# A change to a kernel

A Trainium2 kernel in raw Bass. Each change is traced through the code before it is run; then its result is given, and at the end why.

## The inputs

The reference program's inputs, by name, type and shape:

~~~text
x: float32 [1250, 512]
src: int32 [41250]
dst: int32 [41250]
edge_attr_8: float32 [41250, 8]
L0_gnn_ln_g: float32 [512]
L0_gnn_ln_b: float32 [512]
L0_gnn_Wq: float32 [512, 512]
L0_gnn_bq: float32 [512]
L0_gnn_Wk: float32 [512, 512]
L0_gnn_bk: float32 [512]
L0_gnn_Wv: float32 [512, 512]
L0_gnn_bv: float32 [512]
L0_gnn_W1: float32 [512, 512]
L0_gnn_b1: float32 [512]
L0_gnn_W2: float32 [512, 512]
L0_gnn_b2: float32 [512]
L0_mix_Wq: float32 [512, 512]
L0_mix_bq: float32 [512]
L0_mix_Wk: float32 [512, 512]
L0_mix_bk: float32 [512]
L0_mix_Wv: float32 [512, 512]
L0_mix_bv: float32 [512]
L0_mix_Wp: float32 [512, 512]
L0_mix_bp: float32 [512]
~~~

## The kernel

This version passes the check below. Parts that the changes do not touch are left out, as marked.

~~~python
import concourse.bass as bass
from concourse import mybir
from contextlib import ExitStack
F32 = mybir.dt.float32
BF16 = mybir.dt.bfloat16
I32 = mybir.dt.int32
U32 = mybir.dt.uint32
ALU = mybir.AluOpType
ACT = mybir.ActivationFunctionType
AX = mybir.AxisListType
N, D, H = 1250, 512, 8
HD = D // H
E = 41250
P = 128
NT = 10
NP = NT * P
LAST = N - (NT - 1) * P
KC = D // P
# ... lines 19 to 25 left out
NCH = 22
# ... lines 27 to 31 left out
X = 110
COLS = N + X
CELLS = NP * COLS
FAR = 4.0e6
EMPTY = 1.2345678
BIG = 2.0 ** 126
FLOOR = -9.0e37
SLOTS = 16
AHEAD = tuple(57 * k + 85 for k in range(NCH))
EDGE = tuple(min(a, N) for a in AHEAD[:-1]) + (COLS,)
PARTS = tuple(-(-(b - a) // 57) for a, b in zip((0,) + EDGE, EDGE))
GROUPS = ((0, 512), (512, 512), (1024, COLS - 1024))
READY = (10, 19, 22)
NW = 3 * NT
NU = NW * 4
GT = E // QL
SW = D + 2 * H
# ... lines 49 to 55 stand in the diff
def cols_of(j):
    return min(sum(PIECES[j]) * P, N) - PIECES[j][0] * P
def blocks(g):
    d0, n = GROUPS[g]
# ... lines 60 to 76 stand in the diff
    return 0 <= d < ND
def half(j, n):
    return slice(64 * j, min(64 * j + 64, n))
def emptied(k):
    return 16 * sum(PARTS[k % 4:k + 1:4])
class Count:
    def __init__(self, eng, sem):
        self.eng, self.sem, self.n = eng, sem, 0
    def inc(self, instruction):
        instruction.then_inc(self.sem, 1)
        self.n += 1
    def link(self, instruction):
        self.inc(instruction)
# ... lines 90 to 94 left out
TAU_OF = {what: i for i, what in enumerate(TAU)}
PROJ = [("w1t", m) for m in range(KC)] + [("w12", m) for m in range(KC)] + [("parts",), ("ball",)]
for _j, (_t0, _n) in enumerate(PIECES):
    PROJ += [("q", _j, m) for m in range(KC)] + [("k", _j, m) for m in range(KC)] + [("v", _t0 + i) for i in range(_n)]
for _j, (_t0, _n) in enumerate(PIECES):
    if _j < 2:
        PROJ += [("mq", _j, m) for m in range(KC)]
    for i in range(_n):
        PROJ += [("mk", _t0 + i), ("mv", _t0 + i)]
        if _t0 + i == 0:
            PROJ += [("brow",)]
PROJ += [("mq", 2, 0), ("mq", 2, 1), ("den", 0), ("kvt",), ("mq", 2, 2), ("mq", 2, 3)] + [("kvw", k) for k in range(KC)]
PROJ += [("den", 1), ("den", 2)] + [("my", t) for t in range(NT - 1)]
PROJ_OF = {what: i for i, what in enumerate(PROJ)}
USES = []
# ... lines 110 to 131 stand in the diff
    with ctx:
        ctx.enter_context(nc.allow_non_contiguous_dma(reason="columns of biases; rows of edges"))
        def sb(name, shape, dt=F32):
            return ctx.enter_context(nc.sbuf_tensor(name, shape, dt))
        def sem(name):
            return ctx.enter_context(nc.semaphore(name))
        def dram(name, shape):
            return nc.dram_tensor(name, shape, F32).ap()
        w_tab = dram("w_tab", [CELLS, H])
        kv_rows = dram("kv_rows", [N, 2 * D])
        q_rows = dram("q_rows", [NP, D])
        state = dram("state", [NP, SW])
        XRES = sb("XRES", [P, NT, D])
        KT = sb("KT", [P, KC, COLS])
        QT = sb("QT", [P, KC, NP])
        V = sb("V", [P, NT, D])
        QMN = sb("QMN", [P, KC * NP])
# ... lines 149 to 152 left out
        AR = sb("AR", [P, 21568 - KC * X])
        ident = sb("ident", [P, P])
# ... lines 155 to 182 left out
        xd = sb("xd", [X, NT], U32)
# ... lines 184 to 215 left out
        W1T = KT[:, :, 0:D]
        ball = KT[:, 3, D:2 * D]
# ... lines 218 to 223 left out
        steps1250 = KT[:, 0:3, N:N + 110]
# ... lines 225 to 230 left out
        loser = QMN[0:QL, 3520:3850].rearrange("p (k j) -> p k j", k=NCH)
# ... lines 232 to 235 left out
        oneslot = QMN[0:QL, 0:SLOTS * X].rearrange("p (s x) -> p s x", s=SLOTS)
# ... lines 237 to 242 left out
        sW, dW = ([to[0:QL, m, 4 * P:4 * P + (b - a) * WIN].bitcast(I32).rearrange("p (k w) -> p k w", w=WIN)
                   for m, (a, b) in enumerate(THIRDS)] for to in (QT, KT))
# ... lines 245 to 250 left out
        PT = [[[half[2 * i + hh] for hh in range(2)] for i in range(4)] for half in (wide, wide, narrow)]
# ... lines 252 to 255 left out
        KVx = [ar(10240 + 1024 * i, 1024) for i in range(3)]
        pen = [ar(14192 + 256 * i, 256).bitcast(BF16) for i in range(2)]
# ... lines 258 to 317 left out
        s_kvx = [sem(f"loser_rows_loaded{i}") for i in range(3)]
# ... lines 319 to 341 left out
        s_mqn = sem("mix_q_min")
        s_mqe = sem("mix_q_parts")
        s_qm = sem("mix_q_ready")
        s_mkn = sem("mix_k_min")
        s_mke = sem("mix_k_exp")
        s_km = sem("mix_k_ready")
        s_kv = sem("mix_kv_summed")
        s_kve = sem("mix_kv_ready")
        s_z = sem("mix_z_ready")
        s_zs = sem("mix_z_spread")
        s_zm = sem("mix_q_scaled")
        s_kw = sem("mix_weights_moved")
# ... lines 354 to 360 stand in the diff
        s_nm = sem("shift_ready")
        s_exp = sem("exp_ready")
        s_t = sem("probs_transposed")
        s_th = sem("first_halves_transposed")
        s_mh = sem("first_halves_masked")
        s_pv = sem("values_summed")
        s_vfa = sem("first_values_kept")
        s_vfd = sem("values_merged")
        s_df = sem("shift_change_ready")
        s_fo = sem("shift_factor_ready")
        s_r = sem("inverse_ready")
        s_fp = sem("factor_spread")
# ... lines 373 to 398 left out
        s_kxp = sem("loser_k_transposed")
# ... lines 400 to 412 left out
        def use(what):
            return bank[USE_OF[what] % NB][:, :]
        def turned(a, u):
            w = u // 4
            nb, r = len(blocks(w // NT)), rows_of(w % NT)
            return a[:, 0:nb * P] if r == P else a[:, 0:nb * P].rearrange("p (b q) -> p b q", b=nb)[:, :, 0:r]
        def read(what):
            return s_bk[USE_OF[what] % NB]
        def free(eng, what):
            r = USE_OF[what]
            if r >= NB:
                eng.wait_ge(s_bk[r % NB], r // NB)
        def gone(eng, what):
            r = USE_OF[what]
            eng.wait_ge(s_bk[r % NB], r // NB + 1)
        @block.sync
        def _(sp):
# ... lines 430 to 477 left out
            def load_tile(w):
                g, c = w // NT, w % NT
                d0, n = GROUPS[g]
# ... lines 481 to 488 left out
                sp.dma_start(Wt[w % 2][:, 0:n, :].rearrange("p d h -> p (d h)"), tabw[c, :, d0 * H:(d0 + n) * H]).then_inc(s_wl[w % 2], 16)
            def store_sides(c0, n):
                rows = out[c0 * P:(c0 + n) * P, :].rearrange("(t p) d -> p t d", p=P)
                for a, b in ((160, D), (0, 128)):
                    sp.dma_start(rows[:, :, a:b], XRES[:, c0:c0 + n, a:b]).then_inc(s_out, 16)
            def store_last():
                for c in range(FIN[1][0], NT):
                    r = rows_of(c)
# ... lines 497 to 505 left out
            for w in range(NW):
# ... lines 507 to 513 left out
        def _(pool):
            pool.memset(ztile[:, :], EMPTY).then_inc(s_zt, 1)
            pool.memset(ident[:, :], 0.0).then_inc(s_const, 1)
# ... lines 517 to 521 left out
            pool.affine_select(out=ident[:, :], in_=ident[:, :], compare_op=ALU.not_equal, fill=1.0,
# ... lines 523 to 557 left out
            def general():
# ... lines 559 to 569 left out
                def wait_apart(semaphore, value):
                    pool.wait_ge(semaphore, value)
                    pool.wait_ge(pc.sem, pc.n)
                    pc.inc(pool.tensor_tensor(out=idle[0:1, 0:1], in0=ones[0:1, 0:1], in1=ones[0:1, 0:1], op=ALU.add))
                pc.inc(pool.memset(idle[0:1, 0:1], 0.0))
# ... lines 575 to 607 left out
            for c in range(NT):
# ... lines 609 to 612 left out
                pool.indirect_dma_start(out=KVx[c % 3][0:X, :], out_offset=None, in_=kv_rows,
                                        in_offset=bass.IndirectOffsetOnAxis(ap=xd[:, c:c + 1], axis=0),
                                        bounds_check=N - 1, oob_is_err=False).then_inc(s_kvx[c % 3], 16)
# ... lines 616 to 619 left out
        def _(act):
# ... lines 621 to 632 left out
            for i, a in enumerate((ln_g, ln_b, bq, bk, mbq, b1, b2, mbp)):
# ... lines 634 to 649 left out
            def gain_row(j):
                t0, n = PIECES[j]
                act.wait_ge(s_r2p, j + 1)
                act.activation(r2B[:, t0 * P:(t0 + n) * P], bank[6][:, 0:n * P], ACT.Copy).then_inc(s_r2b, 1)
            def take_x(j):
                t0, n = PIECES[j]
                for k in range(KC):
                    tau = TAU_OF["x", j, k]
                    act.wait_ge(s_tt, tau + 1)
                    act.activation(xnT[:, k, t0 * P:(t0 + n) * P], bank[tau % 2][:, 0:n * P], ACT.Copy).then_inc(s_ta, 1)
            def take_q(j):
                t0, n = PIECES[j]
                for m in range(KC):
# ... lines 663 to 668 left out
                    act.activation(QT[:, m, t0 * P:t0 * P + cols_of(j)], bank[2 + r % 4][:, 0:cols_of(j)], ACT.Identity,
# ... lines 670 to 672 left out
            def k_rows(t):
                tau = TAU_OF["k", t]
                r = rows_of(t)
# ... lines 676 to 678 left out
                act.activation(stg[t % 2][0:r, :], bank[tau % 2][0:r, :], ACT.Copy).then_inc(s_ta, 1)
# ... lines 680 to 683 left out
            def fold_copy(i):
                act.wait_ge(s_bp, 2 * i + 1)
                act.activation(folds[i], bank[7][:, :], ACT.Copy).then_inc((s_fq, s_fk)[i], 1)
            def take_k(j, m):
# ... lines 688 to 695 left out
                act.activation(KT[:, m, a:b], bank[2 + r % 4][:, 0:b - a], ACT.Identity, bias=kbias[:, m:m + 1]).then_inc(s_pf[r % 4], 1)
                if ("k", j, m) in K_BEHIND:
                    k_rows(K_BEHIND["k", j, m])
            def copied(what, to):
                r = PROJ_OF[what]
                act.wait_ge(s_pr, r + 1)
                act.activation(to, bank[2 + r % 4][:, :], ACT.Copy).then_inc(s_pf[r % 4], 1)
# ... lines 703 to 714 left out
            for i, a in enumerate((bv, mbk, mbv)):
# ... lines 716 to 761 left out
            for j, (t0, n) in enumerate(PIECES):
# ... lines 763 to 777 left out
            for k in range(KC):
                taken(act, ("kvw", k))
                act.activation(QM[:, k, 0:D], KVW[:, k, :], ACT.Copy).then_inc(s_kw, 1)
            def general():
                with act.Fori(0, GT) as i:
                    act.wait_ge(s_g3, i + 1)
                    act.activation(g_ex, g_df, ACT.Exp).then_inc(s_ga, 1)
                for c in range(NT):
                    act.wait_ge(s_gp, NT + 3 * GT + 2 * c + 1)
                    act.activation(g_q, bank[0][:, :], ACT.Copy).then_inc(s_ga, 1)
            act.wait_ge(s_flag, 1)
            with act.If(act.value_load(flag[0:1, 0:1], min_val=0, max_val=P) > 0):
                general()
            def exps(u):
                w, p = u // 4, u % 4
                g, c = w // NT, w % NT
                n = GROUPS[g][1]
                act.wait_ge(s_nm, u + 1)
# ... lines 796 to 807 stand in the diff
                if u >= 4:
                    act.wait_ge(s_pv, u - 3)
                act.activation(turned(PT[g][u % 4][hh], u), turned(use(("t", u, hh)), u), ACT.Copy).then_inc(read(("t", u, hh)), 1)
            def keep(w):
                act.wait_ge(s_pv, 4 * w + 4)
                act.activation(num[:, w, :], bank[7][:, :], ACT.Copy).then_inc(s_vfa, 1)
            def change(w):
                act.wait_ge(s_df, w - NT + 1)
                if w > NT:
                    act.wait_ge(s_fp, w - NT)
                act.activation(fo.rearrange("p (h d) -> p h d", h=H), df[:, w % 2, :].unsqueeze(2).to_broadcast([P, H, HD]), ACT.Exp).then_inc(s_fo, 1)
            def inverse(w):
                to = te_last if w == NW - 1 else te
                act.wait_ge(s_r, w - 2 * NT + 1)
                if w > 2 * NT:
                    act.wait_ge(s_rp, w - 2 * NT)
                act.activation(to.rearrange("p (h d) -> p h d", h=H), rd[:, w % 2, :].unsqueeze(2).to_broadcast([P, H, HD]), ACT.Copy).then_inc(s_rb, 1)
            def loser_k(w):
                act.wait_ge(s_kxp, w - 2 * NT + 1)
                act.activation(KT[:, :, N:COLS], use(("l", w))[:, 0:KC * X].rearrange("p (k n) -> p k n", k=KC), ACT.Copy).then_inc(read(("l", w)), 1)
            def root(b):
                c0, n = FIN[b]
                act.wait_ge(s_var, c0 + n)
                act.activation(lr[:, 0, c0:c0 + n], lmv[:, c0:c0 + n, 1], ACT.Sqrt, bias=eps_c[:, :]).then_inc(s_sqr, 1)
            def normed():
                act.wait_ge(s_lg, 2)
                for c in range(FIN[1][0], NT):
                    act.activation(XRES[:, c, :], XRES[:, c, :], ACT.Identity, bias=lr[:, 3, c:c + 1], scale=lr[:, 2, c:c + 1]).then_inc(s_ol, 1)
            def pairs(u):
                probs(u, 0)
                if on_act(u):
# ... lines 839 to 877 stand in the diff
            pairs(NU - 2)
            pairs(NU - 1)
            inverse(NW - 1)
            root(1)
            normed()
            act.wait_ge(s_fin, 1)
            act.dma_start(out[(NT - 1) * P:N, 128:160], XRES[0:LAST, NT - 1, 128:160]).then_inc(s_out, 16)
        @block.tensor
        def _(pe):
            mm = nc.tensor.matmul
            def spread(j):
                t0, n = PIECES[j]
# ... lines 890 to 892 left out
                for i in range(n):
                    last = nc.tensor.transpose(bank[6][:, i * P:(i + 1) * P], r2[:, t0 + i:t0 + i + 1].to_broadcast([P, P]), ident[:, :])
# ... lines 895 to 898 left out
            def transpose_x(j):
                t0, n = PIECES[j]
                pe.wait_ge(s_xn, t0 + n)
                for k in range(KC):
                    tau = TAU_OF["x", j, k]
                    take(tau)
                    for i in range(n):
                        last = nc.tensor.transpose(bank[tau % 2][:, i * P:(i + 1) * P], ta[:, i, k * P:(k + 1) * P], ident[:, :])
# ... lines 907 to 912 left out
            def parts(b, c, w):
                for k in range(KC):
                    last = mm(b[32 * k:32 * k + 32, :], cols[:, c, k:k + 1].to_broadcast([P, 32]), w[:, k, :], start=True, stop=True)
# ... lines 916 to 921 left out
            def fold_sum(i):
                pe.wait_ge((s_fq, s_fk)[i], 1)
                for m in range(KC):
                    last = mm(bank[7][:, m:m + 1], folds[i][:, m * P:(m + 1) * P], fourth[:, 0:1], start=True, stop=True)
# ... lines 926 to 930 left out
            def fold_row_sum():
                pe.wait_ge(s_fr, 1)
                mm(bank[7][:, :], fourth[:, 0:1].to_broadcast([P, P]), folds[0], start=True, stop=True).then_inc(s_bp, 1)
            def qk(what, j, w, ms, src_t):
                n = cols_of(j)
                for m in ms:
                    b = proj((what, j, m))
                    for k in range(KC):
                        last = mm(b[:, 0:n], w[:, k, m * P:(m + 1) * P], src_t(k), start=(k == 0), stop=(k == KC - 1))
# ... lines 940 to 948 left out
            def row_proj(what, t, w, src_t):
                b = proj((what, t))
                r = rows_of(t)
                for k in range(KC):
                    last = mm(b[0:r, :], src_t(k)[:, 0:r], w[:, k, :], start=(k == 0), stop=(k == KC - 1))
# ... lines 954 to 956 left out
            def k_rows(t):
                tau = TAU_OF["k", t]
                r = rows_of(t)
# ... lines 960 to 962 left out
                for k in range(KC):
                    last = nc.tensor.transpose(bank[tau % 2][0:r, k * P:(k + 1) * P], KT[:, k, t * P:t * P + r], ident[:, :])
                last.then_inc(s_tt, 1)
            def w12(m):
                b = proj(("w12", m))
                for k in range(KC):
                    if m == 0:
                        taken(pe, ("w1t", k))
                    last = mm(b[:, :], W1T[:, k, m * P:(m + 1) * P], sW2[:, k, :], start=(k == 0), stop=(k == KC - 1))
# ... lines 972 to 974 left out
            for m in range(KC):
                b = proj(("w1t", m))
                for i in range(KC):
                    last = nc.tensor.transpose(b[:, i * P:(i + 1) * P], sW1[:, i, m * P:(m + 1) * P], ident[:, :])
# ... lines 979 to 983 left out
            nc.tensor.transpose(bank[7][:, 32:32 + 8 * KC], crow, ident[0:8 * KC, 0:8 * KC]).then_inc(s_colp, 1)
# ... lines 985 to 993 left out
            for m in range(KC):
                last = mm(b[:, m:m + 1], ball[:, m * P:(m + 1) * P], fourth[:, 0:1], start=True, stop=True)
            last.then_inc(s_pr, 1)
            fold_sum(0)
            for j, (t0, n) in enumerate(PIECES):
# ... lines 999 to 1014 left out
            def loser_bases():
                pe.wait_ge(s_tot, 1)
                mm(bank[7][0:QL, 0:NT], tri[:, :], tot, start=True, stop=True)
                mm(bank[7][:, 16:16 + NT], ones[:, :], tot, start=True, stop=True).then_inc(s_base, 1)
            def loser_columns():
                pe.wait_ge(s_hot, 1)
                for s in range(SLOTS):
                    last = mm(bank[7][0:X, 32:32 + NT], oneslot[:, s, :], dmx[:, :, s], start=(s == 0), stop=(s == SLOTS - 1))
                last.then_inc(s_xdp, 1)
            def loser_flag():
                pe.wait_ge(s_viol, 1)
                pe.wait_ge(s_xd, 1)
                mm(bank[7][0:1, 64:65], viol[:, 0:1], ones[:, 0:1], start=True, stop=True).then_inc(s_flagp, 1)
            pe.wait_ge(s_w4[3], 16)
            def kv_sum(t):
                r = rows_of(t)
# ... lines 1031 to 1035 left out
                for k in range(KC):
                    at = (k % 2) * 2 * HV
                    if t == 0:
                        last = mm(bank[6 + k // 2][:, at:at + 2 * HV], KM[t % 2][0:r, k * P:(k + 1) * P],
                                  VM[t % 2][0:r, 2 * k:2 * k + 2, :], start=(k % 2 == 0), stop=False, skip_group_check=True)
                    else:
                        for a in range(2):
                            last = mm(bank[6 + k // 2][64 * a:64 * a + 64, at + HV * a:at + HV * a + HV], KM[t % 2][0:r, k * P + 64 * a:k * P + 64 * a + 64],
                                      VM[t % 2][0:r, 2 * k + a, :], start=False, stop=(t == NT - 1), skip_group_check=True)
                last.then_inc(s_kv, 1)
            def den(j):
                t0, n = PIECES[j]
                b = proj(("den", j))
                for k in range(KC):
                    last = mm(b[32 * k:32 * k + 32, 0:cols_of(j)], ksE[:, k, :], QM[:, k, t0 * P:t0 * P + cols_of(j)], start=True, stop=True)
                last.then_inc(s_pr, 1)
            def spread_z(j):
                t0, n = PIECES[j]
                pe.wait_ge(s_z, j + 1)
                for k in range(KC):
                    if j:
                        pe.wait_ge(s_zm, KC * (j - 1) + k + 1)
                    mm(bank[(0, 1, 6, 7)[k]][:, 0:cols_of(j)], pick[32 * k:32 * k + 32, :], zR[32 * k:32 * k + 32, t0 * P:t0 * P + cols_of(j)],
                       start=True, stop=True).then_inc(s_zs, 1)
            def bias_spread():
                b = proj(("brow",))
                taken(pe, ("ball",))
                for m in range(KC):
                    last = nc.tensor.transpose(b[:, m * P:(m + 1) * P], ballc[:, m:m + 1].to_broadcast([P, P]), ident[:, :])
                last.then_inc(s_pr, 1)
            pe.wait_ge(s_ta, TAU_OF["x", 2, KC - 1] + 1)
            for j, (t0, n) in enumerate(PIECES):
# ... lines 1068 to 1086 left out
            for k in range(KC):
                last = nc.tensor.transpose(b[:, k * P:(k + 1) * P], kvBD[:, k, :], ident[:, :])
# ... lines 1089 to 1093 left out
            for k in range(KC):
                b = proj(("kvw", k))
                mm(b[:, :], kvT[:, k, :], sMp[:, k, :], start=True, stop=True).then_inc(s_pr, 1)
# ... lines 1097 to 1106 left out
            def banks_left(pair):
                for i in pair:
                    pe.wait_ge(s_pf[i], (len(PROJ) + 3 - i) // 4)
            def general():
                banks_left(range(4))
                for c in range(NT):
                    if c:
                        pe.wait_ge(s_g0, c + 1)
                    for k in range(KC):
                        last = nc.tensor.transpose(bank[0][:, k * P:(k + 1) * P], QT[:, k, c * P:(c + 1) * P], ident[:, :])
                    last.then_inc(s_gp, 1)
                pe.wait_ge(s_g0, NT + 1)
                with pe.Fori(0, GT) as i:
                    pe.wait_ge(s_g1, i + 1)
                    mm(bank[0][0:QL, 0:QL], g_of.to_broadcast([QL, QL]), ident[0:QL, 0:QL], start=True, stop=True).then_inc(s_gp, 1)
                    pe.wait_ge(s_g2, i + 1)
                    for h in range(H):
                        last = mm(bank[1 + h // 4][0:QL, (h % 4) * QL:(h % 4 + 1) * QL], g_ws[:, h:h + 1].to_broadcast([QL, QL]), ident[0:QL, 0:QL], start=True, stop=True)
                    last.then_inc(s_gp, 1)
                    pe.wait_ge(s_g4, i + 1)
                    mm(bank[3][0:QL, :], g_eq, g_r[:, H:H + D], start=True, stop=True)
                    mm(bank[4][0:QL, 0:H], g_eq, g_r[:, 0:H], start=True, stop=True).then_inc(s_gp, 1)
                with pe.Fori(0, NT) as i:
                    pe.wait_ge(s_g6, i + 1)
                    for k in range(KC):
                        last = nc.tensor.transpose(bank[0][:, k * P:(k + 1) * P], g_prod[:, k * P:(k + 1) * P], ident[:, :])
                    last.then_inc(s_gp, 1)
                    pe.wait_ge(s_ga, i + GT + 1)
                    for k in range(KC):
                        last = mm(bank[1][:, :], g_q[:, k * P:(k + 1) * P], W12[:, k, :], start=(k == 0), stop=(k == KC - 1))
                    last.then_inc(s_gp, 1)
                    pe.wait_ge(s_g7, i + 1)
# ... lines 1139 to 1193 stand in the diff
                if part == 0:
                    for hh in range(2):
                        pe.wait_ge(s_exp, 2 * u + hh + 1)
                        free(pe, ("t", u, hh))
                for i, (a, rws, _) in enumerate(bl):
                    for hh in range(2):
                        rows = half((hh + part) % 2, r)
                        last = mm(use(("t", u, hh))[0:rws, i * P + rows.start:i * P + rows.stop], ws[g][u % 4][hh][rows, a:a + rws], ident[rows, rows],
                                  start=(part == 0 and i == 0), stop=(part == 1 and i == len(bl) - 1), is_transpose=True)
                        if i == len(bl) - 1:
                            if part:
                                last.then_inc(s_t, 1)
                            else:
                                th.inc(last)
            def spread_half(f, b, part, done):
                rows = half(part, P)
                for p in range(KC):
                    last = mm(b[:, p * P + rows.start:p * P + rows.stop], f[rows, p * P:(p + 1) * P], ident[rows, rows],
                              start=(part == 0 and p == 0), stop=(part == 1 and p == KC - 1), is_transpose=True)
                if part:
                    last.then_inc(done, 1)
                else:
                    th.inc(last)
            def factor_half(w, part):
                if part == 0:
                    pe.wait_ge(s_fo, w - NT + 1)
                    free(pe, ("f", w))
                spread_half(fo, use(("f", w)), part, s_fp)
            def inverse_half(w, part):
                if part == 0:
# ... lines 1224 to 1252 stand in the diff
                for k in range(KC):
                    last = mm(bank[7][0:r, :], QM[:, k, N - r:N], QM[:, k, 0:D], start=(k == 0), stop=(k == KC - 1))
                last.then_inc(s_ly, 1)
            def values(u):
                w, p = u // 4, u % 4
                g, c = w // NT, w % NT
                r = rows_of(c)
                for hh in range(2):
                    gone(pe, ("t", u, hh))
                if u == 0:
                    pe.wait_ge(s_la, 1)
                if p == 0 and w >= 1:
                    if w - 1 < NT:
# ... lines 1266 to 1269 left out
                for i, (a, rws, t) in enumerate(bl):
                    for hh in range(2):
                        h = 2 * p + hh
                        v = V[0:rws, t, h * HD:(h + 1) * HD] if t is not None else KVx[c % 3][0:rws, D + h * HD:D + (h + 1) * HD]
                        last = mm(bank[7][64 * hh:64 * hh + 64, p * P:p * P + r], v, PT[g][u % 4][hh][0:rws, i * P:i * P + r],
                                  start=(i == 0), stop=(i == len(bl) - 1))
                last.then_inc(s_pv, 1)
            def turn(f, b, done):
                for p in range(KC):
                    last = mm(b[:, p * P:(p + 1) * P], f[:, p * P:(p + 1) * P], ident[:, :],
                              start=(p == 0), stop=(p == KC - 1), is_transpose=True)
                last.then_inc(done, 1)
            def factor(w):
                pe.wait_ge(s_fo, w - NT + 1)
                free(pe, ("f", w))
                turn(fo, use(("f", w)), s_fp)
            def inverse(w):
                pe.wait_ge(s_rb, w - 2 * NT + 1)
                free(pe, ("r", w))
                turn(te_last if w == NW - 1 else te, use(("r", w)), s_rp)
            def ffn(w):
                gone(pe, ("r", w))
                free(pe, ("y", w))
# ... lines 1293 to 1326 stand in the diff
        @block.vector
        def _(dve):
            ch = Count(dve, s_d)
            v = nc.vector
            ch.link(v.memset(sW[0][0:5, 0, :], -1))
            v.memset(dW[0][0:5, 0, :], -1).then_inc(s_pad, 1)
            v.memset(pay[96:P, :, :, :], 0.0).then_inc(s_pad, 1)
            v.memset(XRES[96:P, NT - 1, :], 0.0).then_inc(s_xpad, 1)
            v.memset(idx[96:P, :, :], int(FAR))
            v.memset(viol[:, :], 0.0)
            v.memset(wx[:, :, :], 0.0)
            v.memset(QT[:, :, N:NP], 0.0)
            def edges(i):
# ... lines 1340 to 1347 left out
            def detect(k):
                span = view(key, key.offset + k * WIN + 1, (key.ap[0], (1, CJ), (1, HALO - 1)))
                ch.link(v.tensor_tensor(same, span, key[:, k, HALO:WIN].unsqueeze(2).to_broadcast([QL, CJ, HALO - 1]), ALU.is_equal))
                ch.link(v.tensor_reduce(loser[:, k, :], same, AX.X, ALU.max))
                v.scalar_tensor_tensor(out=idx[0:QL, k, :], in0=loser[:, k, :], scalar=FAR, in1=cell[:, k, :], op0=ALU.mult, op1=ALU.add).then_inc(s_idx, 1)
            def order_checks():
                for i, (c, d, op) in enumerate(((HALO - 1, WIN - 1, ALU.is_lt), (0, CJ, ALU.is_equal))):
                    for m, (a, b) in enumerate(THIRDS):
# ... lines 1356 to 1363 left out
            def place_checks():
                ch.link(v.tensor_tensor(dtmp, dc[:, :, :], limits[0:QL, :].unsqueeze(2).to_broadcast([QL, NCH, CJ]), ALU.is_ge))
                ch.link(v.tensor_reduce(viol[:, 3:4], dtmp, AX.XY, ALU.max))
                for i in range(2):
                    ch.link(v.tensor_reduce(viol[:, 4 + i:5 + i], dc[:, READY[i]:NCH, :], AX.XY, ALU.min))
                    ch.link(v.tensor_scalar(viol[:, 4 + i:5 + i], viol[:, 4 + i:5 + i], float(GROUPS[i + 1][0]), None, ALU.is_lt))
            def moments(j):
                t0, n = PIECES[j]
                dve.wait_ge(s_xb if j == 0 else s_x[j], 32 if j == 2 else 16)
                for t in range(t0, t0 + n):
# ... lines 1374 to 1376 left out
                    ch.inc(v.bn_aggr(MV[:, t, :], stat[:, :]))
# ... lines 1378 to 1424 left out
            def take_v(t):
                r = PROJ_OF["v", t]
                dve.wait_ge(s_pr, r + 1)
                n = rows_of(t)
                v.tensor_tensor(V[0:n, t, :], bank[2 + r % 4][0:n, :], bias_row[0][0:n, :], ALU.add).then_inc(s_pf[r % 4], 1)
            dve.wait_ge(s_const, 14)
            v.tensor_copy(identb[:, :], ident[:, :])
            ch.link(v.tensor_reduce(fourth[:, :], ident[:, :].rearrange("p (k h) -> p h k", k=KC)[:, 0:H, :], AX.X, ALU.add))
# ... lines 1433 to 1484 left out
            def list_tops(i, c):
                third = lambda a: a.rearrange("p (a b) -> p a b", a=3)
                ch.link(v.tensor_tensor(third(e1), third(flat(c[:, :, :])), steps1250[0:QL, :, :], ALU.add))
                ch.link(v.tensor_tensor(e1, e1, flat(loser), ALU.mult))
# ... lines 1489 to 1491 left out
            def list_cells():
                ch.link(v.tensor_reduce(viol[:, 7:8], flat(loser), AX.X, ALU.add))
# ... lines 1494 to 1509 left out
                v.tensor_reduce(tot, oc1, AX.X, ALU.add).then_inc(s_tot, 1)
            def list_slots():
# ... lines 1512 to 1516 left out
                ch.link(v.tensor_reduce(viol[:, 8:9], bank[7][0:QL, 16:16 + NT], AX.X, ALU.max))
                ch.link(v.tensor_scalar(viol[:, 8:9], viol[:, 8:9], float(X), None, ALU.is_gt))
                ch.link(v.tensor_tensor(slm, cum, adj.unsqueeze(2).to_broadcast([QL, NT, SLOTS]), ALU.add))
                ch.link(v.tensor_tensor(slm, slm, oc1, ALU.mult))
                ch.link(v.tensor_reduce(sl, slm.rearrange("p c s -> p s c"), AX.X, ALU.add))
# ... lines 1522 to 1525 left out
                v.tensor_tensor(oneslot, sl.unsqueeze(2).to_broadcast([QL, SLOTS, X]), iota[0:QL, 0:X].unsqueeze(1).to_broadcast([QL, SLOTS, X]), ALU.is_equal).then_inc(s_hot, 1)
                v.tensor_reduce(viol[:, 0:1], viol[:, 1:9], AX.X, ALU.max).then_inc(s_viol, 1)
            def list_columns():
                dve.wait_ge(s_xdp, 1)
                v.tensor_copy(xd[:, :], bank[7][0:X, 32:32 + NT]).then_inc(s_xd, 1)
# ... lines 1531 to 1546 left out
            def mix_k(t):
                r = PROJ_OF["mk", t]
                dve.wait_ge(s_pr, r + 1)
                n = rows_of(t)
# ... lines 1551 to 1598 left out
            def mask(w):
                n = GROUPS[w // NT][1]
                dve.wait_ge(s_wl[w % 2], 16 * (w // 2 + 1))
                v.tensor_scalar(pen[w % 2][:, 0:n], Wt[w % 2][:, 0:n, 0], EMPTY, -BIG, ALU.is_equal, ALU.mult).then_inc(s_pen, 1)
# ... lines 1603 to 1624 left out
            for t in range(NT - 1):
                r = PROJ_OF["my", t]
                dve.wait_ge(s_pr, r + 1)
                n = rows_of(t)
# ... lines 1629 to 1633 left out
            def general():
                gc = Count(dve, s_gd)
                heads = lambda a: a.rearrange("p (h d) -> p h d", h=H)
                over = lambda a: a.unsqueeze(2).to_broadcast([QL, H, HD])
                ch2 = Count(dve, s_g0)
                v.memset(g_init[:, 0:H], FLOOR)
                ch2.inc(v.memset(g_init[:, H:SW], 0.0))
                for c in range(NT):
# ... lines 1642 to 1644 left out
                    ch2.inc(v.tensor_copy(g_q, bank[0][:, :]))
                dve.wait_ge(s_gl, 48)
                per = 14
                with dve.Fori(0, GT) as i:
# ... lines 1649 to 1657 left out
                    gc.link(v.tensor_reduce(g_last, g_prod[0:QL, 0:QL], AX.X, ALU.max))
# ... lines 1659 to 1661 left out
                    gc.link(v.tensor_reduce(g_sc, heads(g_prod[0:QL, :]), AX.X, ALU.add))
# ... lines 1663 to 1668 left out
                    gc.link(v.tensor_reduce(g_tm, g_b, AX.X, ALU.max))
# ... lines 1670 to 1674 left out
                    v.tensor_tensor(heads(g_r[:, H:H + D]), heads(g_kv[:, D:2 * D]), over(g_ex[:, H:2 * H]), ALU.mult).then_inc(s_g4, 1)
                    gc.link(v.tensor_tensor(g_new[:, H:2 * H], g_st[0:QL, H:2 * H], g_ex[:, 0:H], ALU.mult))
                    gc.link(v.tensor_tensor(heads(g_new[:, 2 * H:SW]), heads(g_st[0:QL, 2 * H:SW]), over(g_ex[:, 0:H]), ALU.mult))
# ... lines 1678 to 1682 left out
                gc.link(v.tensor_scalar(pen[0], Wt[0][:, 0:GROUPS[0][1], 0], EMPTY, -BIG, ALU.is_equal, ALU.mult))
# ... lines 1684 to 1699 left out
            def weighted(u, hh):
                w, p = u // 4, u % 4
                g, c = w // NT, w % NT
                n = GROUPS[g][1]
# ... lines 1704 to 1706 left out
                dve.wait_ge(s_s[2 * (u % 2) + hh], u // 2 + 1)
                v.tensor_tensor_reduce(out=ws[g][u % 4][hh][:, 0:n], in0=use(("s", u, hh))[:, 0:n], in1=Wt[w % 2][:, 0:n, h],
                                       scale=1.0, scalar=MX[g - 1][:, c, h:h + 1] if g else FLOOR, op0=ALU.mult, op1=ALU.max,
                                       accum_out=MX[g][:, c, h:h + 1]).then_inc(read(("s", u, hh)), 1)
            def last_mix():
                r = rows_of(NT - 1)
                dve.wait_ge(s_ly, 1)
                v.tensor_tensor(XRES[0:r, NT - 1, :], bank[7][0:r, :], XRES[0:r, NT - 1, :], ALU.add).then_inc(s_la, 1)
            def shift_of(u):
                w, p = u // 4, u % 4
                g, c = w // NT, w % NT
                for hh in range(2):
                    gone(dve, ("s", u, hh))
                v.tensor_scalar(nmx[:, u % 4, :], MX[g][:, c, 2 * p:2 * p + 2], -1.0, None, ALU.mult).then_inc(s_nm, 1)
            def odd_probs(u):
# ... lines 1722 to 1725 left out
                v.tensor_copy(turned(PT[g][u % 4][1], u), turned(use(("t", u, 1)), u)).then_inc(read(("t", u, 1)), 1)
# ... lines 1727 to 1741 left out
            def rescaled(w):
                g, c = w // NT, w % NT
                to = tm if g == 2 else num[:, c, :]
                dve.wait_ge(s_fp, w - NT + 1)
                if g == 1:
                    dve.wait_ge(s_vfa, c + 1)
                v.tensor_tensor(to, use(("f", w)), num[:, c, :], ALU.mult).then_inc(read(("f", w)), 1)
# ... lines 1749 to 1755 left out
            def scaled(w):
                dve.wait_ge(s_rp, w - 2 * NT + 1)
                if 2 * NT < w < NW - 1:
                    dve.wait_ge(s_y, w - 2 * NT)
                v.tensor_tensor(tb_last if w == NW - 1 else tb, use(("r", w)), tm, ALU.mult).then_inc(read(("r", w)), 1)
            def added(w):
                c = w - 2 * NT
                dve.wait_ge(s_y, c + 1)
                v.tensor_tensor(XRES[:, c, :], use(("y", w)), XRES[:, c, :], ALU.add).then_inc(read(("y", w)), 1)
# ... lines 1765 to 1783 left out
            def bits(b):
# ... lines 1785 to 1791 left out
                four = lambda a: a.rearrange("p t (a b) -> p t a b", b=16)
                ch.link(v.tensor_tensor(four(ht), four(ht), down16[:, :].unsqueeze(1).unsqueeze(1).to_broadcast([P, n, 3, 16]), ALU.mult))
                v.tensor_tensor(dg[:, :, 8:9], dg[:, :, 6:7], dg[:, :, 7:8], ALU.mult)
                ch.link(v.tensor_reduce(dg[:, :, 0:3], four(ht), AX.X, ALU.max))
# ... lines 1796 to 1822 left out
            for d in range(ND):
                w, q = d // 2, d % 2
                if q == 0:
                    late = w > 2 * NT
# ... lines 1827 to 1832 left out
                    if d >= 1 and not late:
                        odd_of(2 * d - 2)
                    weighted(2 * d + 1, 0)
                    if not late:
                        shift_of(2 * d)
                    weighted(2 * d + 1, 1)
                    if d >= 1 and not late:
                        odd_of(2 * d - 1)
                    if late:
                        shift_of(2 * d)
                    shift_of(2 * d + 1)
                    if 2 * NT <= w - 2:
                        scaled(w - 2)
                    if late:
                        odd_of(2 * d - 2)
                        odd_of(2 * d - 1)
                    if NT <= w - 1:
                        denominators(w - 1)
# ... lines 1851 to 1863 stand in the diff
                        if d < ND - 1:
                            added(w - 2)
                        else:
                            shift_of(2 * d + 1)
                            added(w - 2)
                    if d < ND - 1:
                        shift_of(2 * d + 1)
                    odd_of(2 * d - 2)
                    odd_of(2 * d - 1)
            change(NW - 1)
            merged(NW - 2)
            scaled(NW - 2)
            centred(0)
            denominators(NW - 1)
# ... lines 1878 to 1880 left out
            rescaled(NW - 1)
            merged(NW - 1)
            scaled(NW - 1)
            bits(0)
            added(NW - 2)
            added(NW - 1)
# ... lines 1887 to 1895 left out
def kernel(**inputs):
# ... lines 1897 to 1906 left out
    for i, (shape, dtype) in enumerate(_OUTS):
# ... lines 1908 to 1913 left out
~~~

## The check

Each version is built for the chip and then run in the instruction-level simulator with its race detector on. The run must end, and the outputs must be finite and agree with the reference within bounds. A version can fail by a data race, a semaphore race, a deadlock, NaN or inf, wrong values, a read of memory that it has not written, or a refusal by the build. The simulator fills memory that was never written with NaN and refuses most reads of bytes that still belong to an earlier tile.

## Change 1, to the kernel above

~~~diff
--- before.py
+++ after.py
@@ -49,7 +49,6 @@
 ND = NU // 2
 NB = 7
 ODD_ON_ACT = ((0, 1, 2), (0, 1, 2, 3), (0, 1, 2))
-OVER_MASK = ((), (), ((1, 0), (1, 1), (3, 0), (3, 1)))
 FIN = ((0, 8), (8, 2))
 def rows_of(t):
     return LAST if t == NT - 1 else P
@@ -60,17 +59,6 @@
     return ((0, P, 8), (P, LAST, 9), (N - d0, X, None)) if g == 2 else tuple((i * P, P, d0 // P + i) for i in range(4))
 def on_act(u):
     return u % 4 in ODD_ON_ACT[u // 4 // NT]
-def laid(u, hh):
-    return u > 5 and (u % 4, hh) in OVER_MASK[u // 4 // NT] and not partly_written(USE_OF["s", u, hh] - NB)
-def partly_written(r):
-    return USES[r][0] == "t" and rows_of(USES[r][1] // 4 % NT) < P
-def lay_order(d):
-    late = d // 2 >= 2 * NT
-    if d % 2:
-        order = ((1, 0), (0, 0), (0, 1), (1, 1))
-    else:
-        order = ((1, 0), (1, 1)) if late else ((1, 1), (0, 0), (0, 1))
-    return [(2 * d + 2 + i, hh) for i, hh in order if d + 1 < ND and laid(2 * d + 2 + i, hh)]
 def four(d):
     return [(2 * d + i // 2, i % 2) for i in range(4)]
 def in_halves(d):
@@ -110,22 +98,24 @@
 for _d in range(ND + 4):
     _w, _q = _d // 2, _d % 2
     if _d < ND:
-        USES += [("s",) + x for x in four(_d)]
+        USES += [("s", 2 * _d, 0), ("s", 2 * _d, 1)]
     if _q == 0 and 2 * NT <= _w - 2 < NW - 1:
         USES += [("r", _w - 2)]
     if _q == 1 and NT <= _w - 1 < NW:
         USES += [("f", _w - 1)]
     if _d == ND + 1:
         USES += [("r", NW - 1)]
-    if _q == 1 and 2 * NT <= _w - 2 < NW:
-        USES += [("y", _w - 2)]
+    if 1 <= _d <= ND:
+        USES += [("t", 2 * _d - 2, 0), ("t", 2 * _d - 2, 1)]
+    if _d < ND:
+        USES += [("s", 2 * _d + 1, 0), ("s", 2 * _d + 1, 1)]
     if _q == 1 and 2 * NT <= _w + 1 < NW:
         USES += [("l", _w + 1)]
     if 1 <= _d <= ND:
-        USES += [("t",) + x for x in four(_d - 1)]
+        USES += [("t", 2 * _d - 1, 0), ("t", 2 * _d - 1, 1)]
+    if _q == 1 and 2 * NT <= _w - 2 < NW:
+        USES += [("y", _w - 2)]
 USE_OF = {what: i for i, what in enumerate(USES)}
-LAID = [x for d in range(ND) for x in lay_order(d)]
-LAID_OF = {x: i for i, x in enumerate(LAID)}
 def gps_layer(nc, x, src, dst, w_edge, ln_g, ln_b, Wq, bq, Wk, bk, Wv, bv, W1, b1, W2, b2,
               mWq, mbq, mWk, mbk, mWv, mbv, mWp, mbp, out):
     ctx = ExitStack()
@@ -354,7 +344,6 @@
         s_ly = sem("last_mix_ready")
         s_la = sem("last_mix_added")
         s_wl = [sem(f"tile_loaded{i}") for i in range(2)]
-        s_laid = sem("mask_laid")
         s_pen = sem("mask_ready")
         s_s = [sem(f"scores_ready{i}") for i in range(4)]
         s_bk = [sem(f"bank_read{i}") for i in range(NB)]
@@ -796,12 +785,6 @@
                 for hh in range(2):
                     act.activation(ws[g][u % 4][hh][:, 0:n], ws[g][u % 4][hh][:, 0:n], ACT.Exp, bias=nmx[:, u % 4, hh:hh + 1],
                                    accum_out=DG[g][:, c, 2 * p + hh:2 * p + hh + 1]).then_inc(s_exp, 1)
-            def lay_mask(u, hh):
-                w = u // 4
-                n = GROUPS[w // NT][1]
-                act.wait_ge(s_pen, w + 1)
-                free(act, ("s", u, hh))
-                act.activation(use(("s", u, hh))[:, 0:n], pen[w % 2][:, 0:n], ACT.Copy).then_inc(s_laid, 1)
             def probs(u, hh):
                 g = u // 4 // NT
                 act.wait_ge(s_t, 2 * u + hh + 1)
@@ -839,39 +822,26 @@
                     probs(u, 1)
             for d in range(ND):
                 w, q = d // 2, d % 2
-                late = w >= 2 * NT
-                if q == 0:
-                    if late:
-                        pairs(2 * d - 2)
+                if d == 0:
+                    exps(0)
+                    exps(1)
+                elif q == 0:
+                    pairs(2 * d - 2)
                     if NT <= w - 1:
                         change(w - 1)
                     if 2 <= w <= NT + 1:
                         keep(w - 2)
-                    if d >= 1 and not late:
-                        pairs(2 * d - 2)
-                    for u, hh in lay_order(d):
-                        lay_mask(u, hh)
-                    if d >= 1:
-                        pairs(2 * d - 1)
                     exps(2 * d)
+                    pairs(2 * d - 1)
                     exps(2 * d + 1)
                 else:
                     if 2 * NT <= w - 1:
                         inverse(w - 1)
+                    pairs(2 * d - 2)
+                    exps(2 * d)
                     if 2 * NT <= w + 1 < NW:
                         loser_k(w + 1)
-                    pairs(2 * d - 2)
-                    if not late:
-                        pairs(2 * d - 1)
-                    for u, hh in lay_order(d):
-                        if hh == 0:
-                            lay_mask(u, hh)
-                    if late:
-                        pairs(2 * d - 1)
-                    exps(2 * d)
-                    for u, hh in lay_order(d):
-                        if hh == 1:
-                            lay_mask(u, hh)
+                    pairs(2 * d - 1)
                     exps(2 * d + 1)
             change(NW - 1)
             root(0)
@@ -1139,55 +1109,32 @@
             pe.wait_ge(s_flag, 1)
             with pe.If(pe.value_load(flag[0:1, 0:1], min_val=0, max_val=P) > 0):
                 general()
-            def scores(d):
-                w, q = d // 2, d % 2
+            def scores(u):
+                w, p = u // 4, u % 4
                 g, c = w // NT, w % NT
                 d0, n = GROUPS[g]
-                if g == 2 and q == 0:
+                if g == 2 and p == 0:
                     gone(pe, ("l", w))
-                for p in (2 * q, 2 * q + 1):
-                    u = 4 * w + p
-                    over = [laid(u, hh) for hh in range(2)]
-                    bs = [use(("s", u, hh)) for hh in range(2)]
-                    qs = [QT[64 * hh:64 * hh + 64, p, c * P:(c + 1) * P] for hh in range(2)]
-                    if u in (1, 2):
-                        banks_left((2 * u - 2, 2 * u - 1))
-                    for hh in range(2):
-                        if over[hh]:
-                            pe.wait_ge(s_laid, LAID_OF[u, hh] + 1)
-                        else:
-                            free(pe, ("s", u, hh))
-                    for hh in range(2):
-                        last = mm(bs[hh][:, 0:n], qs[hh], KT[64 * hh:64 * hh + 64, p, d0:d0 + n], start=not over[hh], stop=over[hh], skip_group_check=over[hh])
-                        if over[hh]:
-                            last.then_inc(s_s[2 * (p % 2) + hh], 1)
-                    if g == 2 and p == 2 * q:
-                        mask_half(u, 0)
-                if g == 2:
-                    mask_half(2 * d, 1)
-                    mask_half(2 * d + 1, 0)
-                    mask_half(2 * d + 1, 1)
-                else:
-                    for part in range(2):
-                        for u in (2 * d, 2 * d + 1):
-                            mask_half(u, part)
+                if u in (1, 2):
+                    banks_left((2 * u - 2, 2 * u - 1))
+                for hh in range(2):
+                    free(pe, ("s", u, hh))
+                for hh in range(2):
+                    mm(use(("s", u, hh))[:, 0:n], QT[64 * hh:64 * hh + 64, p, c * P:(c + 1) * P], KT[64 * hh:64 * hh + 64, p, d0:d0 + n], start=True, stop=False)
             mh, th = Count(pe, s_mh), Count(pe, s_th)
-            masked = {}
             def mask_half(u, part):
                 w, n = u // 4, GROUPS[u // 4 // NT][1]
-                bare = [hh for hh in range(2) if not laid(u, hh)]
-                if bare and part:
-                    pe.wait_ge(s_mh, masked[u])
-                elif bare:
+                if part:
+                    pe.wait_ge(s_mh, mh.n)
+                else:
                     pe.wait_ge(s_pen, w + 1)
-                for hh in bare:
+                for hh in range(2):
                     rows = half((hh + part) % 2, P)
                     last = mm(use(("s", u, hh))[:, 0:n], identb[rows, :], pen[w % 2][rows, 0:n], start=False, stop=(part == 1))
                     if part:
                         last.then_inc(s_s[2 * (u % 2) + hh], 1)
                     else:
                         mh.inc(last)
-                        masked[u] = mh.n
             def turn_halves(u, part):
                 g, r = u // 4 // NT, rows_of(u // 4 % NT)
                 bl = blocks(g)
@@ -1224,29 +1171,46 @@
                     pe.wait_ge(s_rb, w - 2 * NT + 1)
                     free(pe, ("r", w))
                 spread_half(te, use(("r", w)), part, s_rp)
-            def halves(d, q):
-                w = (d + 1) // 2
-                fac = q == 1 and NT <= w - 1 < 2 * NT - 1
-                inv = q == 0 and 2 * NT <= w - 2 < NW - 1
-                done = [0, 0, 0]
-                if fac or inv:
-                    if fac:
-                        factor_half(w - 1, 0)
-                    else:
-                        inverse_half(w - 2, 0)
-                    done[2] = th.n
-                for i in range(2):
-                    turn_halves(2 * d + i, 0)
-                    done[i] = th.n
-                if fac or inv:
-                    pe.wait_ge(s_th, done[2])
-                    if fac:
-                        factor_half(w - 1, 1)
-                    else:
-                        inverse_half(w - 2, 1)
-                for i in range(2):
-                    pe.wait_ge(s_th, done[i])
-                    turn_halves(2 * d + i, 1)
+            def loser_half(w, part):
+                c = w - 2 * NT
+                if part == 0:
+                    pe.wait_ge(s_kvx[c % 3], 16 * (c // 3 + 1))
+                    free(pe, ("l", w))
+                rows = half(part, X)
+                for k in range(KC):
+                    last = mm(use(("l", w))[:, k * X + rows.start:k * X + rows.stop], KVx[c % 3][rows, k * P:(k + 1) * P], ident[rows, rows],
+                              start=(part == 0 and k == 0), stop=(part == 1 and k == KC - 1), is_transpose=True)
+                if part:
+                    last.then_inc(s_kxp, 1)
+                else:
+                    th.inc(last)
+            def spreads(d, part):
+                w, q = d // 2, d % 2
+                if q == 0 and 2 * NT <= w - 2 < NW - 1:
+                    inverse_half(w - 2, part)
+                if q == 1 and NT <= w - 1 < NW:
+                    factor_half(w - 1, part)
+            def pair_step(d, i):
+                u, older = 2 * d + i, 2 * d - 2 + i
+                if d < ND:
+                    scores(u)
+                    mask_half(u, 0)
+                loser = i == 1 and d % 2 == 1 and 2 * NT <= d // 2 + 1 < NW
+                if i == 0:
+                    spreads(d, 0)
+                if loser:
+                    loser_half(d // 2 + 1, 0)
+                if d >= 1:
+                    turn_halves(older, 0)
+                if d < ND:
+                    mask_half(u, 1)
+                pe.wait_ge(s_th, th.n)
+                if i == 0:
+                    spreads(d, 1)
+                if loser:
+                    loser_half(d // 2 + 1, 1)
+                if d >= 1:
+                    turn_halves(older, 1)
             def last_mix():
                 r = rows_of(NT - 1)
                 pe.wait_ge(s_kw, KC)
@@ -1293,34 +1257,20 @@
                 for k in range(KC):
                     last = mm(use(("y", w)), (tb_last if w == NW - 1 else tb)[:, k * P:(k + 1) * P], W12[:, k, :], start=(k == 0), stop=(k == KC - 1))
                 last.then_inc(s_y, 1)
-            def loser_k(w):
-                c = w - 2 * NT
-                pe.wait_ge(s_kvx[c % 3], 16 * (c // 3 + 1))
-                free(pe, ("l", w))
-                for k in range(KC):
-                    last = mm(use(("l", w))[:, k * X:(k + 1) * X], KVx[c % 3][0:X, k * P:(k + 1) * P], ident[0:X, 0:X],
-                              start=(k == 0), stop=(k == KC - 1), is_transpose=True)
-                last.then_inc(s_kxp, 1)
             for d in range(ND + 4):
                 w, q = d // 2, d % 2
-                if d < ND:
-                    scores(d)
+                if d <= ND:
+                    pair_step(d, 0)
+                    pair_step(d, 1)
                 if d == 1:
                     last_mix()
-                if q == 0 and 2 * NT <= w - 2 < NW - 1 and not in_halves(d - 1):
-                    inverse(w - 2)
-                if q == 1 and 2 * NT - 1 <= w - 1 < NW:
-                    factor(w - 1)
                 if d == ND + 1:
+                    factor(NW - 1)
                     values(NU - 2)
                     values(NU - 1)
                     inverse(NW - 1)
                 if q == 1 and 2 * NT <= w - 2 < NW:
                     ffn(w - 2)
-                if q == 1 and 2 * NT <= w + 1 < NW:
-                    loser_k(w + 1)
-                if in_halves(d - 1):
-                    halves(d - 1, q)
                 if 2 <= d <= ND:
                     values(2 * d - 4)
                     values(2 * d - 3)
@@ -1851,13 +1801,13 @@
                 else:
                     weighted(2 * d, 0)
                     weighted(2 * d, 1)
+                    shift_of(2 * d)
+                    if NT <= w - 1:
+                        rescaled(w - 1)
                     weighted(2 * d + 1, 0)
-                    shift_of(2 * d)
                     weighted(2 * d + 1, 1)
                     if w + 1 < NW:
                         mask(w + 1)
-                    if NT <= w - 1:
-                        rescaled(w - 1)
                     if d == 1:
                         last_mix()
                     if 2 * NT <= w - 2:
~~~

### Trace

1. The diff, hunk by hunk.
- `OVER_MASK`, `laid`, `partly_written`, `lay_order` go: masks are no longer copied into PSUM by ACT.
- `USES` is reordered, which alters every use's bank (`USE_OF % NB`, NB=7) and count. `LAID` and `LAID_OF` go.
- Semaphore `s_laid` goes.
- ACT: `lay_mask` goes, and the loop reorders `pairs`, `exps`, `change`, `keep`, `inverse`, `loser_k`.
- PE: `scores` takes one u. `mask_half` always runs both halves. `halves` becomes `spreads` and `pair_step`, and `loser_half` replaces the full-height `loser_k`. The main loop is rewritten.
- DVE, odd d: `shift_of(2 * d)` and `rescaled(w - 1)` move before `weighted(2 * d + 1, 0)`.

2. Does PE acquire banks in `USES` order? NU=120, ND=60, NW=30. For each d the list gives s(2d)×2, then r or f, t(2d-2)×2, s(2d+1)×2, l, t(2d-1)×2, y. `pair_step(d,0)` does `scores(2d)`, `spreads(d,0)`, `turn_halves(2d-2,0)`. `pair_step(d,1)` does `scores(2d+1)`, `loser_half`, `turn_halves(2d-1,0)`. `ffn` then takes y. At d=60: r28, t118, t119. At d=61: f29, r29, y28, matching `factor(NW-1)`, `inverse(NW-1)`, `ffn(28)`. At d=63: y29. Each `loser_half`/`spreads` condition equals the `USES` condition for d≤60. The orders agree.

3. First trips. s0 takes banks 0,1; s1 banks 2,3; s2 banks 4,5; t0 bank 6, then bank 0. `banks_left((2 * u - 2, 2 * u - 1))` at u=1 covers pf 0,1 (banks 2,3) and at u=2 pf 2,3 (banks 4,5), as needed. Bank 6 used to go first to s(3,0). It is now first written later on PE, after `s_exp` for u=0. Any wait on its earlier user in lines 1097 to 1106 stands ahead of both; those lines are left out. At d=0 `pe.wait_ge(s_th, th.n)` waits for 0 and is met at once.

4. Ring with 8 uses (plain d): use r needs r-7 read. s(2d,0) needs s(2d-2,1). s(2d,1) needs t(2d-4,0). t(2d-2,0) needs t(2d-4,1), and t(2d-2,1) needs s(2d-1,0). s(2d+1,0) needs s(2d-1,1), and s(2d+1,1) needs t(2d-3,0). t(2d-1,0) needs t(2d-3,1), and t(2d-1,1) needs s(2d,0). All but the last belong to the previous d. s(2d,0) is read by `weighted(2d,0)`, whose `s_s` comes from `mask_half(2d,1)` in the preceding `pair_step`. This closes.

5. Can ACT and DVE close a cycle at even d? ACT runs `pairs(2d-2)`, `exps(2d)`, `pairs(2d-1)`, `exps(2d+1)`. `exps(2d)` needs `shift_of(2d)`. In the untouched even branch that shift follows `weighted(2d+1,0)`, or both halves when late. Those need `mask_half(2d+1,1)`, which on PE follows `turn_halves(2d-1,0)`. That waits for `exps(2d-1)`, the last ACT item of d-1. It does not need `exps(2d)`, so there is no cycle. `pairs(2d-1)` needs `turn_halves(2d-1,1)`, equally free of it. `odd_of(2d-1)` (u%4=3 in groups 0 and 2) stands after both `weighted(2d+1,·)`. The PT wait `s_pv >= u-3` for u=2d-2 asks for `values(2d-6)`, issued by PE in d-1.

6. Odd d with extras: s0 s1 f2 t3 t4 s5 s6 l7 t8 t9 y10.
- t9 needs f2 read before PE passes `turn_halves(2d-1,0)` and so before `mask_half(2d+1,1)`. Would DVE be stuck in `weighted(2d+1)`? `rescaled(w - 1)` now stands ahead of it. It waits for `s_fp`, raised by `factor_half(w-1,1)` in `pair_step(d,0)`. That needs `change(w-1)`, which ACT issued at the even d. It closes only because the move was made.
- l7 needs s0 and t8 needs s1, both read by `weighted(2d,·)`. y10 needs t3, read by `pairs(2d-2)` before `exps(2d)`.
- `loser_k(w+1)` on ACT waits for `s_kxp` from `pair_step(d,1)`, which requires `exps(2d-1)` only.

7. Following even d, with r (first use after y10 numbered 11): s11 needs t4, s12 needs s5, r13 needs s6, t14 needs l7, t15 needs t8, s16 needs t9, s17 needs y10, t18 needs s11, t19 needs s12. y10 is read by `added(w-2)` in DVE's odd branch, before `shift_of(2d+1)`, and `ffn` waits on nothing from that shift. The next odd s0 needs r13, read by `scaled(w-2)` at even d after `inverse_half(w-2,1)`. The w=22 start, where r has no preceding y, gives the same kinds of dependency.

8. End. d=59 is s0 s1 f2 t3 t4 s5 s6 t7 t8 y9. r28 needs t3; t118 needs t4 and s5; t119 needs s6 and t7; f29 needs t8; r29 needs y9; y28 needs r28; y29 needs t(118,0). y9 is y27, read in the `else` branch of DVE at d=59. `factor(NW-1)` at d=61 waits for ACT's tail `change(NW-1)`, fed by DVE's tail `change(NW-1)`. No loop appears.

9. Row tiles and banks. The Trainium skill says two row tiles must not write one bank at the same time. `scores` hh=0 uses rows 0–63 and hh=1 rows 64–127. Mask part 0 uses `half(hh)`, the same row tile for the same bank. Part 1 swaps after `pe.wait_ge(s_mh, mh.n)`, where mh.n already includes both part-0 increments of this u. Turns, spreads and the loser swap after `pe.wait_ge(s_th, th.n)`. Nothing swaps earlier.

10. Accumulation bits. `scores` has `start=True`, the masks `start=False`, and `stop` comes at part 1. Transposes between them go to other banks. In `loser_half` the k=0 part-0 start writes all 128 partitions and so clears the whole bank. Later pieces land in distinct columns: 64 then 46 of each 110, 440 in all, within 512. K=46 at partition 64 has matching `KVx[rows]` and `ident[rows, rows]`. Every column ACT reads has been written.

11. Does `loser_k(w+1)` overwrite `KT[:, :, N:COLS]` while `scores` of w still reads it? `loser_half` is issued after `scores(2d+1)` with p=3. The page on TensorE states that matmuls complete in program order, so `s_kxp` proves those reads done. `gone(pe, ("l", w))` guards the next tile.

12. Counts. Each (u,hh) now raises `s_s` once, in mask part 1, matching `u // 2 + 1`. `s_t` rises in the order hh 0, 1, older u first. Each f, r, l gives one increment, in part 1 or in the tail's `turn`. A bank holds one unread use at a time, so `s_bk` counts cannot be met by another use even though ACT and DVE both increment them.

13. Other reuse. `mask(w+1)` overwrites the pen of w-1 after `weighted(2d+1,1)`, so PE has finished w-1, and ACT no longer reads pen. `keep(w-2)` needs `values(2d-5)`, issued at d-1, while PE's later `values` wait for it. `tm` is rewritten by `rescaled(w-1)` after `scaled(w-2)` of the even d. `te` is guarded by `s_rp`, and `fo`, against PE's reads, by `s_fp`. Waits inside `weighted` and `load_tile` are left out. The turns of u-4 still precede the masks of u on PE.

14. No fault follows from the printed lines. The riskiest new access is t(2d-1,1) taking the bank of f at odd late d, a deadlock if the read came late. `rescaled(w - 1)` placed before `weighted(2 * d + 1, 0)` closes it. The forecast is a pass, with the left-out waits as the remaining doubt.

Verdict before the run: it passes the check (chance of passing: 85 in 100).

### Result

The version passed the check. It also gave the right result on a Trainium2 chip.

## Why change 1 passed

A near version failed with a data race:

~~~text
RaceCondition: Single-core race (core 0)
WRITE(KT) without proper synchronization with prior op READ(KT) which is PE instruction #3098, but this WRITE is only synchronized with PE instructions through #3097.
Prior Instruction I-7572 :  PE Matmult wait:S[bank_read5]>=48 out=[dt.float32@bank4_set:[[512, 128], [1, 336]]] in=[dt.float32@KT_set+5104:[[5440, 64], [1, 336]], dt.float32@QT_set+3840:[[5120, 64], [1, 128]]] start_tensor_calc=True stop_tensor_calc=False tile_size=(64, 128) tile_position=(0, 0) 
[cut]
~~~

From that version to this one:

~~~diff
--- before.py
+++ after.py
@@ -104,6 +104,4 @@
     if _q == 1 and NT <= _w - 1 < NW:
         USES += [("f", _w - 1)]
-    if _q == 1 and 2 * NT <= _w + 1 < NW:
-        USES += [("l", _w + 1)]
     if _d == ND + 1:
         USES += [("r", NW - 1)]
@@ -112,4 +110,6 @@
     if _d < ND:
         USES += [("s", 2 * _d + 1, 0), ("s", 2 * _d + 1, 1)]
+    if _q == 1 and 2 * NT <= _w + 1 < NW:
+        USES += [("l", _w + 1)]
     if 1 <= _d <= ND:
         USES += [("t", 2 * _d - 1, 0), ("t", 2 * _d - 1, 1)]
@@ -839,7 +839,7 @@
                         inverse(w - 1)
                     pairs(2 * d - 2)
+                    exps(2 * d)
                     if 2 * NT <= w + 1 < NW:
                         loser_k(w + 1)
-                    exps(2 * d)
                     pairs(2 * d - 1)
                     exps(2 * d + 1)
@@ -1191,6 +1191,4 @@
                 if q == 1 and NT <= w - 1 < NW:
                     factor_half(w - 1, part)
-                if q == 1 and 2 * NT <= w + 1 < NW:
-                    loser_half(w + 1, part)
             def pair_step(d, i):
                 u, older = 2 * d + i, 2 * d - 2 + i
@@ -1198,6 +1196,9 @@
                     scores(u)
                     mask_half(u, 0)
+                loser = i == 1 and d % 2 == 1 and 2 * NT <= d // 2 + 1 < NW
                 if i == 0:
                     spreads(d, 0)
+                if loser:
+                    loser_half(d // 2 + 1, 0)
                 if d >= 1:
                     turn_halves(older, 0)
@@ -1207,4 +1208,6 @@
                 if i == 0:
                     spreads(d, 1)
+                if loser:
+                    loser_half(d // 2 + 1, 1)
                 if d >= 1:
                     turn_halves(older, 1)
~~~

The riskiest spot is `act.activation(KT[:, :, N:COLS], ...)` in `loser_k(w + 1)`. It overwrites columns that the four pairs of tile w still read as scores. The only printed signal that orders it behind the last of those pairs is `act.wait_ge(s_kxp, w - 2 * NT + 1)`, raised by part 1 of `loser_half`. That signal covers only the PE work issued before it, so the transpose must follow `scores(2 * d + 1)`. The condition `loser = i == 1 and ...` places it there. The TensorE page of the Trainium skill says matmuls complete in program order.

The near version called `loser_half` from `spreads`, hence at i == 0, before the last pair's scores. The message names that read. KT offset 5104 is 3 × 1360 + 1024, so p = 3 with d0 = 1024 and n = 336. QT offset 3840 is 3 × 1280, so c = 0. That is `scores(83)`, hh = 0, at d = 41, against `loser_k(21)`. Synchronization through #3097 likely comes from the s_t wait in `pairs(2 * d - 2)`, met by the turn just before these scores.

The use "l" moves in `USES` with the call, so banks are still taken in list order. `gone(pe, ("l", w))` guards the first score of the next tile.

The trace in hindsight. The forecast was right. Step 11 decided it: it named the overwrite of `KT[:, :, N:COLS]` and closed it with the order of `loser_half` after `scores(2d+1)`. Step 14 instead ranks the bank of f as riskiest.

Step 1 overstates where it says the new `USES` order alters every use's bank and count. The first six uses, the scores of u = 0, 1 and 2, keep banks 0 to 5. Nothing later in the trace rests on it.

Step 6 is false where it says `s_kxp` "requires `exps(2d-1)` only". It also needs `s_kvx`, the read of s(2d,0) for l7, the read of s(2d,1) for t8, and the read of f2, because `turn_halves(2d-1,0)` stands before part 1 of `loser_half`. None of these needs a later ACT item, so the conclusion holds.

Steps 3 and 13 leave waits in left-out lines open. The pass settles them for the check's run.

To carry over. When a PE transpose that signals an overwrite of an operand buffer is moved among matmuls reading that buffer, check that its signalling part is issued after the last such read, pair by pair.
